# A change to a kernel

A Trainium2 kernel in Tile for eight cores. Each change is traced through the code before it is run; then its result is given, and at the end why.

## The inputs

From the reference program:

~~~python
kernel_name = 'mk_conv_seq_d2_conv_nchw512_r2_33354e'
~~~

The reference program's inputs, by name, type and shape, before any split over the cores:

~~~text
x: bfloat16 [8, 256, 32, 32]
L0_conv_Wq: bfloat16 [32, 256]
L0_conv_bq: bfloat16 [32]
L0_conv_Wk: bfloat16 [32, 256]
L0_conv_bk: bfloat16 [32]
L0_conv_Wv: bfloat16 [256, 256]
L0_conv_bv: bfloat16 [256]
L0_conv_gamma: bfloat16 [1]
L1_conv_norm_w: bfloat16 [256]
L1_conv_norm_b: bfloat16 [256]
L1_conv_q_w: bfloat16 [256, 256]
L1_conv_q_b: bfloat16 [256]
L1_conv_k_w: bfloat16 [256, 256]
L1_conv_k_b: bfloat16 [256]
L1_conv_v_w: bfloat16 [256, 256]
L1_conv_v_b: bfloat16 [256]
L1_conv_proj_w: bfloat16 [256, 256]
L1_conv_proj_b: bfloat16 [256]
~~~

## The kernel

This version passes the check below.

~~~python
from contextlib import ExitStack
import ml_dtypes
import numpy as np
from concourse import mybir
from concourse.kernels.custom_comms.operand import get_peer_info
from concourse.libnrt import ArmIdentity
BF = mybir.dt.bfloat16
F32 = mybir.dt.float32
AF = mybir.ActivationFunctionType
ALU = mybir.AluOpType
AX = mybir.AxisListType
EPS = 1e-5
def input_shard_spec():
    return {"x": (("core_a", "core_b", "hbm"), None, None, None)}
def _consts():
    c = np.zeros((128, 384), np.float32)
    c[:, 0:128] = np.eye(128)
    c[:, 128:256] = np.kron(np.eye(16), np.ones((8, 8))) / 8192.0
    rep = np.zeros((32, 128), np.float32)
    rep[:, 0:32] = np.eye(32)
    rep[:, 64:96] = np.eye(32)
    c[0:32, 256:384] = rep
    return c.astype(ml_dtypes.bfloat16), rep.astype(ml_dtypes.bfloat16)
def _chip(arm):
    base = int(arm) // 8 * 8
    return [ArmIdentity(base + k, n=256) for k in range(8)]
def kernel(tc, ins, outs):
    nc = tc.nc
    out = outs[0]
    ins = {n: t[tuple(slice(None) for _ in t.shape)] for n, t in ins.items()}
    POOL, SP = mybir.EngineType.Pool, mybir.EngineType.SP
    ENG = {mybir.EngineType.PE, mybir.EngineType.Activation, mybir.EngineType.DVE, mybir.EngineType.Pool, mybir.EngineType.SP}
    V, S, T, G = nc.vector, nc.scalar, nc.tensor, nc.gpsimd
    cnp, rnp = _consts()
    cdram = nc.inline_tensor(cnp, name="consts")
    rdram = nc.inline_tensor(rnp, name="repc")
    col = lambda ap: ap.rearrange("(k p) -> p k", p=128)
    with (
        tc.sbuf_pool(name="const", bufs=1) as cp,
        tc.sbuf_pool(name="work", bufs=2) as wp,
        tc.psum_pool(name="ps", bufs=2) as pp,
        tc.manual_schedule(engines=ENG),
        ExitStack() as stack,
    ):
        big = lambda name: pp.tile([128, 2, 512], F32, name=name, tag="big", bufs=3)
        one = lambda name: pp.tile([128, 512], F32, name=name, tag="one", bufs=2)
        wqk = cp.tile([32, 512], BF, name="wqk")
        rep = cp.tile([32, 128], BF, name="rep")
        bqk = cp.tile([32, 2], BF, name="bqk")
        cst = cp.tile([128, 256], BF, name="cst")
        xb = cp.tile([128, 2, 1024], BF, name="xb")
        wv = cp.tile([128, 2, 256], BF, name="wv")
        qw = cp.tile([128, 2, 256], BF, name="qw")
        kw = cp.tile([128, 2, 256], BF, name="kw")
        vw = cp.tile([128, 2, 256], BF, name="vw")
        pw = cp.tile([128, 2, 256], BF, name="pw")
        gam = cp.tile([128, 1], BF, name="gam")
        cols = cp.tile([128, 6, 2], BF, name="cols")
        xv = ins["x"].rearrange("b (k p) h w -> p (b k) (h w)", p=128)
        wrow = lambda n: ins[n].rearrange("(k p) c -> p k c", p=128)
        nc.sync.dma_start(out=xb[:, :, 0:512], in_=xv[:, :, 0:512])
        nc.scalar.dma_start(out=wqk[:, 256:512], in_=ins["L0_conv_Wk"])
        nc.sync.dma_start(out=xb[:, :, 512:1024], in_=xv[:, :, 512:1024])
        nc.gpsimd.dma_start(out=wqk[:, 0:256], in_=ins["L0_conv_Wq"])
        nc.scalar.dma_start(out=rep[:], in_=rdram[:])
        nc.gpsimd.dma_start(out=bqk[:, 0:1], in_=ins["L0_conv_bq"].unsqueeze(1))
        nc.gpsimd.dma_start(out=bqk[:, 1:2], in_=ins["L0_conv_bk"].unsqueeze(1))
        nc.scalar.dma_start(out=cst[:], in_=cdram[:, 0:256])
        nc.sync.dma_start(out=wv[:], in_=wrow("L0_conv_Wv"))
        nc.gpsimd.dma_start(out=gam[:], in_=ins["L0_conv_gamma"].unsqueeze(0).to_broadcast([128, 1]))
        for j, n in enumerate(("L0_conv_bv", "L1_conv_norm_w", "L1_conv_norm_b", "L1_conv_q_b", "L1_conv_v_b", "L1_conv_proj_b")):
            nc.gpsimd.dma_start(out=cols[:, j, :], in_=col(ins[n]))
        for t, n in ((qw, "L1_conv_q_w"), (kw, "L1_conv_k_w"), (pw, "L1_conv_proj_w"), (vw, "L1_conv_v_w")):
            nc.sync.dma_start(out=t[:], in_=wrow(n))
        BV, NW, NB, QB, VB, PB = range(6)
        ident = cst[:, 0:128]
        CH = [(0, 0, 256), (0, 256, 256), (0, 512, 512), (1, 0, 512), (1, 512, 512)]
        NCH = len(CH)
        fin = [cp.tile([128, w], BF, name=f"fin{c}") for c, (_, _, w) in enumerate(CH)]
        recv = [cp.tile([128, 8, w], BF, name=f"recv{c}") for c, (_, _, w) in enumerate(CH)]
        ov = out.rearrange("b (k p) h w -> p b k (h w)", p=128)
        cc = stack.enter_context(tc.collective(replica_groups=[list(range(8))], shared_outs=[r[:] for r in recv], sems=NCH))
        warm = cp.tile([128, 512], BF, name="warm")
        oh = cp.tile([128, 1], F32, name="oh")
        ones = cp.tile([1, 128], BF, name="ones")
        half = cp.tile([128, 2], F32, name="half")
        vT = cp.tile([128, 8, 264], BF, name="vT")
        V.memset(warm[:], 0.0)
        V.memset(oh[:], 0.0)
        V.memset(oh[32:33, :], 1.0)
        V.memset(oh[96:97, :], 1.0)
        V.memset(ones[:], 1.0)
        V.memset(half[:], -0.5)
        V.memset(vT[:, :, 256:257], 1.0)
        def heat(n, w=512):
            pw_ = one("heat")
            for _ in range(n):
                T.matmul(pw_[:, 0:w], warm[:, 0:128], warm[:, 0:w], start=True, stop=True)
        heat(7)
        w2 = cp.tile([128, 4, 128], BF, name="w2")
        bb0 = cp.tile([128, 2], F32, name="bb0")
        psk, psq = one("psk"), one("psq")
        for k in range(2):
            T.matmul(psk[:, k * 128:(k + 1) * 128], wqk[:, 256 + k * 128:256 + (k + 1) * 128], rep[:], start=True, stop=True)
        for k in range(2):
            T.matmul(psq[:, k * 128:(k + 1) * 128], wqk[:, k * 128:(k + 1) * 128], rep[:], start=True, stop=True)
        V.tensor_copy(w2[:, 2:4, :], psk[:, 0:256].rearrange("p (a b) -> p a b", a=2))
        S.copy(w2[:, 0:2, :], psq[:, 0:256].rearrange("p (a b) -> p a b", a=2))
        psb = one("psb")
        T.matmul(psb[:, 0:2], rep[:], bqk[:], start=True, stop=True)
        V.tensor_copy(bb0[:, 0:1], psb[:, 0:1])
        V.tensor_add(bb0[:, 1:2], psb[:, 1:2], oh[:])
        q4 = cp.tile([128, 1024], BF, name="q4")
        k4 = cp.tile([128, 1024], BF, name="k4")
        def project(dst, wi, h):
            for k in range(2):
                T.matmul(dst, w2[:, wi + k, :], xb[:, k, h * 512:(h + 1) * 512], start=k == 0, stop=k == 1)
        pk0, pk1, pq0, pq1 = big("pk0"), big("pk1"), big("pq0"), one("pq1")
        project(pk0[:, 0, :], 2, 0)
        project(pk1[:, 0, :], 2, 1)
        project(pq0[:, 0, :], 0, 0)
        project(pq1[:], 0, 1)
        V.tensor_scalar(k4[:, 0:512], pk0[:, 0, :], bb0[:, 1:2], None, ALU.add)
        S.activation(k4[:, 512:1024], pk1[:, 0, :], AF.Identity, bias=bb0[:, 1:2])
        V.tensor_scalar(q4[:, 0:128], pq0[:, 0, 0:128], bb0[:, 0:1], None, ALU.add)
        V.tensor_scalar(q4[:, 128:512], pq0[:, 0, 128:512], bb0[:, 0:1], None, ALU.add)
        S.activation(q4[:, 512:1024], pq1[:], AF.Identity, bias=bb0[:, 0:1])
        x1 = cp.tile([128, 2, 1024], BF, name="x1")
        negm = cp.tile([128, 8], BF, name="negm")
        sums = cp.tile([128, 4, 2, 2], F32, name="sums")
        gamf = cp.tile([128, 1], F32, name="gamf")
        gbv = cp.tile([128, 2], F32, name="gbv")
        gm = cp.tile([128, 128], F32, name="gm")
        E, P, A, O = {}, {}, {}, {}
        tl = lambda t: slice(t * 128, (t + 1) * 128)
        def scores0(t):
            E[t] = big(f"e{t}")
            for h in range(2):
                r = 64 * h
                T.matmul(E[t][:, h, :], q4[r:r + 64, tl(t)], k4[r:r + 64, h * 512:(h + 1) * 512], start=True, stop=True)
        def rowmax0(t):
            V.tensor_reduce(negm[:, t:t + 1], E[t][:], AX.XY, ALU.max, negate=True)
        def mbcast(t):
            T.matmul(E[t][:, 0, 0:128], negm[:, t:t + 1].to_broadcast([128, 128]), ident, start=True, stop=True)
        def mcopy(t):
            S.copy(q4[32:33, tl(t)], E[t][32:33, 0, 0:128])
            G.tensor_copy(q4[96:97, tl(t)], q4[32:33, tl(t)])
        def scoresT0(t):
            for b in range(4):
                for a in range(2):
                    r = 64 * a
                    T.matmul(E[t][:, a, b * 128:(b + 1) * 128], k4[r:r + 64, tl(a * 4 + b)], q4[r:r + 64, tl(t)], start=True, stop=True)
        def exp0(t, parts=1):
            P[t] = wp.tile([128, 8, 128], BF, name=f"p{t}", tag="pT", bufs=3)
            if parts == 1:
                S.activation(P[t][:], E[t][:].rearrange("p a (b w) -> p (a b) w", b=4), AF.Exp)
            else:
                for a in range(2):
                    S.activation(P[t][:, a * 4:a * 4 + 4, :], E[t][:, a, :].rearrange("p (b w) -> p b w", b=4), AF.Exp)
        def av0(t, lo, hi):
            if lo == 0:
                A[t] = one(f"a{t}")
            for j in range(lo, hi):
                T.matmul(A[t][:, 0:257], P[t][:, j, :], vT[:, j, 0:257], start=j == 0, stop=j == 7)
        def norm0(t, eng):
            rs = wp.tile([128, 1], F32, name="rs", tag="rs", bufs=4)
            O[t] = wp.tile([128, 256], BF, name=f"o{t}", tag="on", bufs=4)
            V.reciprocal(rs[:], A[t][:, 256:257])
            if eng == "S":
                S.activation(O[t][:], A[t][:, 0:256], AF.Identity, scale=rs[:])
            elif eng == "V":
                V.tensor_scalar(O[t][:], A[t][:, 0:256], rs[:], None, ALU.mult)
            else:
                V.tensor_scalar(O[t][:, 0:128], A[t][:, 0:128], rs[:], None, ALU.mult)
                S.activation(O[t][:, 128:256], A[t][:, 128:256], AF.Identity, scale=rs[:])
        def trans0(p):
            for k in range(2):
                for a in range(2):
                    T.matmul(A[2 * p + 1][:, k * 256 + a * 128:k * 256 + (a + 1) * 128], O[2 * p + a][:, k * 128:(k + 1) * 128],
                             ident, start=True, stop=True)
        def resid0(p):
            cs = slice(p * 256, (p + 1) * 256)
            for k in range(2):
                V.scalar_tensor_tensor(x1[:, k, cs], A[2 * p + 1][:, k * 256:(k + 1) * 256], gbv[:, k:k + 1], xb[:, k, cs],
                                       ALU.add, ALU.add, accum_out=sums[:, p, k, 0:1])
        def square0(p):
            cs = slice(p * 256, (p + 1) * 256)
            sq = wp.tile([128, 256], BF, name="sq", tag="sq")
            for k in range(2):
                S.activation(sq[:], x1[:, k, cs], AF.Square, accum_out=sums[:, p, k, 1:2])
        def vals0(jp):
            pv = one("pv")
            for a in range(2):
                j = jp * 2 + a
                for k in range(2):
                    T.matmul(pv[:, a * 256:(a + 1) * 256], xb[:, k, tl(j)], wvT[:, k, :], start=k == 0, stop=k == 1)
            S.copy(vT[:, jp * 2:jp * 2 + 2, 0:256], pv[:].rearrange("p (a b) -> p a b", a=2))
        m1 = cp.tile([128, 2, 256], BF, name="m1")
        pwT = cp.tile([128, 2, 256], BF, name="pwT")
        wpv = cp.tile([128, 2, 256], BF, name="wpv")
        u0 = cp.tile([128, 2], F32, name="u0")
        pbf = cp.tile([128, 2], F32, name="pbf")
        sp2 = lambda ap: ap.rearrange("p (a b) -> p a b", a=2)
        def prep():
            pa = big("pm1")
            for k in range(2):
                for o in range(2):
                    T.matmul(pa[:, 0, k * 256:(k + 1) * 256], qw[:, o, k * 128:(k + 1) * 128], kw[:, o, :], start=o == 0, stop=o == 1)
            for o in range(2):
                for k in range(2):
                    T.matmul(pa[:, 1, k * 256 + o * 128:k * 256 + (o + 1) * 128], pw[:, o, k * 128:(k + 1) * 128], ident, start=True, stop=True)
            V.tensor_copy(pwT[:], sp2(pa[:, 1, :]))
            V.tensor_scalar(m1[:], sp2(pa[:, 0, :]), 1.0 / 16.0, None, ALU.mult)
        def prep2():
            pb = big("pm2")
            for k in range(2):
                for m in range(2):
                    T.matmul(pb[:, 0, k * 256:(k + 1) * 256], vw[:, m, k * 128:(k + 1) * 128], pwT[:, m, :], start=m == 0, stop=m == 1)
            for k in range(2):
                for o in range(2):
                    T.matmul(pb[:, 1, k:k + 1], kw[:, o, k * 128:(k + 1) * 128], cols[:, QB, o:o + 1], start=o == 0, stop=o == 1)
            V.tensor_copy(wpv[:], sp2(pb[:, 0, :]))
            V.tensor_scalar(u0[:], pb[:, 1, 0:2], 1.0 / 16.0, None, ALU.mult)
            V.tensor_copy(pbf[:], cols[:, PB, :])
        scores0(0)
        scores0(1)
        rowmax0(0)
        V.tensor_copy(gamf[:], gam[:])
        wvT = cp.tile([128, 2, 256], BF, name="wvT")
        pst = one("pst")
        for k in range(2):
            for o in range(2):
                T.matmul(pst[:, k * 256 + o * 128:k * 256 + (o + 1) * 128], wv[:, o, k * 128:(k + 1) * 128], ident, start=True, stop=True)
        S.activation(wvT[:], pst[:].rearrange("p (a b) -> p a b", a=2), AF.Identity, scale=gamf[:])
        vals0(0)
        vals0(1)
        G.tensor_copy(gm[:], cst[:, 128:256])
        V.tensor_scalar(gbv[:], cols[:, BV, :], gamf[:], None, ALU.mult)
        for n in range(8):
            mbcast(n)
            mcopy(n)
            if n + 1 < 8:
                rowmax0(n + 1)
            if n >= 1:
                exp0(n - 1)
            if n == 0:
                vals0(2)
                vals0(3)
            pair = (n - 4) // 2 if n >= 4 and n % 2 == 0 else None
            if pair is not None:
                trans0(pair)
            if n >= 2:
                av0(n - 2, 0, 4 if n == 7 else 8)
            scoresT0(n)
            if n == 7:
                av0(n - 2, 4, 8)
            if n >= 2:
                norm0(n - 2, "S")
            if pair is not None:
                resid0(pair)
                square0(pair)
            if n + 2 < 8:
                scores0(n + 2)
            if n == 7:
                prep()
        exp0(7, 2)
        trans0(2)
        av0(6, 0, 8)
        norm0(6, "S")
        resid0(2)
        square0(2)
        prep2()
        av0(7, 0, 8)
        norm0(7, "V")
        heat(4, 128)
        trans0(3)
        resid0(3)
        square0(3)
        heat(10, 128)
        pg = one("pg")
        for p in range(4):
            T.matmul(pg[:, 0:4], gm[:], sums[:, p, :, :], start=p == 0, stop=p == 3)
        pgv = pg[:, 0:4].rearrange("p (k s) -> p k s", k=2)
        msq = cp.tile([128, 2], F32, name="msq")
        nvar = cp.tile([128, 2], F32, name="nvar")
        rstd = cp.tile([128, 2], F32, name="rstd")
        ga = cp.tile([128, 2], F32, name="ga")
        gb = cp.tile([128, 2], BF, name="gb")
        gbh = cp.tile([128, 2], F32, name="gbh")
        uu = cp.tile([128, 2], F32, name="uu")
        uug = cp.tile([128, 2], F32, name="uug")
        ma = cp.tile([128, 2, 256], BF, name="ma")
        va = cp.tile([128, 2, 256], BF, name="va")
        brow = cp.tile([128, 256], BF, name="brow")
        g2 = cp.tile([128, 2, 1024], BF, name="g2")
        heat(8)
        S.activation(msq[:], pgv[:, :, 0], AF.Square)
        V.tensor_sub(nvar[:], pgv[:, :, 1], msq[:])
        V.tensor_scalar(nvar[:], nvar[:], 0.0, EPS, ALU.max, ALU.add)
        G.tensor_tensor(rstd[:], nvar[:], half[:], ALU.pow)
        V.tensor_mul(ga[:], rstd[:], cols[:, NW, :])
        for k in range(2):
            V.tensor_scalar(ma[:, k, :], m1[:, k, :], ga[:, k:k + 1], None, ALU.mult)
        V.tensor_mul(gbh[:], pgv[:, :, 0], ga[:])
        V.tensor_sub(gb[:], cols[:, NB, :], gbh[:])
        for k in range(2):
            V.tensor_scalar(va[:, k, :], wpv[:, k, :], ga[:, k:k + 1], None, ALU.mult)
        vr = cp.tile([128, 8, 256], BF, name="vr")
        vs = cp.tile([128, 8, 256], BF, name="vs")
        pall = cp.tile([128, 8, 1024], BF, name="pall")
        s1 = cp.tile([128, 8], F32, name="s1")
        r1 = cp.tile([128, 8], F32, name="r1")
        nm = cp.tile([128, 8], F32, name="nm")
        F = {}
        def gmm(h, alloc):
            for kk in range(2):
                F[h, kk] = alloc(f"g2p{h}{kk}")
                f = F[h, kk] = F[h, kk][:, 0, :] if alloc is big else F[h, kk][:]
                for k in range(2):
                    T.matmul(f, ma[:, k, kk * 128:(kk + 1) * 128], x1[:, k, h * 512:(h + 1) * 512], start=k == 0, stop=k == 1)
        def gev(h):
            hs = slice(h * 512, (h + 1) * 512)
            V.tensor_scalar(g2[:, 0, hs], F[h, 0], uu[:, 0:1], ga[:, 0:1], ALU.add, ALU.mult)
            S.activation(g2[:, 1, hs], F[h, 1], AF.Identity, scale=ga[:, 1:2], bias=uug[:, 1:2])
        vraw = cp.tile([128, 2, 512], BF, name="vraw")
        bro2 = brow[:].unsqueeze(1).to_broadcast([128, 2, 256])
        def values1(jp):
            pv = one("pv1")
            for a in range(2):
                j = jp * 2 + a
                for k in range(2):
                    T.matmul(pv[:, a * 256:(a + 1) * 256], x1[:, k, tl(j)], va[:, k, :], start=k == 0, stop=k == 1)
            dst = vr[:, jp * 2:jp * 2 + 2, :]
            if jp < 2:
                V.tensor_tensor(dst, sp2(pv[:]), bro2, ALU.add)
            else:
                S.copy(vraw[:, jp - 2, :], pv[:])
                G.tensor_tensor(dst, sp2(vraw[:, jp - 2, :]), bro2, ALU.add)
        E1 = {}
        def scores1(t):
            E1[t] = big(f"f{t}")
            for h in range(2):
                for k in range(2):
                    T.matmul(E1[t][:, h, :], g2[:, k, tl(t)], x1[:, k, h * 512:(h + 1) * 512], start=k == 0, stop=k == 1)
        def rowmax1(t):
            V.tensor_reduce(nm[:, t:t + 1], E1[t][:], AX.XY, ALU.max, negate=True)
        def exp1(t):
            S.activation(pall[:, t, :], E1[t][:].rearrange("p a b -> p (a b)"), AF.Exp, bias=nm[:, t:t + 1], accum_out=s1[:, t:t + 1])
        def scale1(t):
            V.reciprocal(r1[:, t:t + 1], s1[:, t:t + 1])
            if t < 6:
                G.tensor_scalar(vs[:, t, :], vr[:, t, :], r1[:, t:t + 1], 1.0, ALU.mult, ALU.mult)
            else:
                V.tensor_scalar(vs[:, t, :], vr[:, t, :], r1[:, t:t + 1], None, ALU.mult)
        PO = {}
        def av_start(c):
            k, lo, w = CH[c]
            PO[c] = one(f"po{c}")[:, 0:w] if c < 2 else big(f"po{c}")[:, 0, 0:w]
            T.matmul(PO[c], ident, x1[:, k, lo:lo + w], start=True, stop=False)
        def av_mm(c, t):
            k, lo, w = CH[c]
            T.matmul(PO[c], vs[:, t, k * 128:(k + 1) * 128], pall[:, t, lo:lo + w], start=False, stop=t == 7)
        def finish(c):
            k = CH[c][0]
            if c % 2 == 0:
                S.activation(fin[c][:], PO[c], AF.Identity, bias=pbf[:, k:k + 1])
            else:
                V.tensor_scalar(fin[c][:], PO[c], pbf[:, k:k + 1], None, ALU.add)
        gmm(0, big)
        pu = one("pu")
        for k in range(2):
            for o in range(2):
                T.matmul(pu[:, k:k + 1], m1[:, o, k * 128:(k + 1) * 128], gb[:, o:o + 1], start=o == 0, stop=o == 1)
        pbr = one("pbr")
        for k in range(2):
            T.matmul(pbr[:, 0:256], gb[:, k:k + 1].to_broadcast([128, 128]), wpv[:, k, :], start=k == 0, stop=False)
        for m in range(2):
            T.matmul(pbr[:, 0:256], cols[:, VB, m:m + 1].to_broadcast([128, 128]), pwT[:, m, :], start=False, stop=m == 1)
        V.tensor_add(uu[:], pu[:, 0:2], u0[:])
        V.tensor_mul(uug[:], uu[:], ga[:])
        gev(0)
        S.copy(brow[:], pbr[:, 0:256])
        values1(0)
        values1(1)
        scores1(0)
        rowmax1(0)
        scores1(1)
        values1(2)
        values1(3)
        gmm(1, one)
        rowmax1(1)
        exp1(0)
        gev(1)
        scores1(2)
        for t in range(1, 8):
            if t + 1 < 8:
                rowmax1(t + 1)
            exp1(t)
            scale1(t - 1)
            if t + 2 < 8:
                scores1(t + 2)
            if t == 2:
                av_start(0)
                av_start(1)
            if t >= 2:
                av_mm(0, t - 2)
                av_mm(1, t - 2)
        scale1(7)
        for t in (6, 7):
            av_mm(0, t)
            av_mm(1, t)
        finish(0)
        finish(1)
        for c in range(2, NCH):
            av_start(c)
            for t in range(8):
                av_mm(c, t)
            finish(c)
        for arm in tc.SwitchCoreId([POOL, SP], n=256):
            me = arm.logical % 8
            chip = _chip(arm)
            if me == 0:
                inc = sum(bin(get_peer_info(a.pa, arm.pa).peer_dma_mask).count("1") for a in chip if a.logical != arm.logical)
                cc.wait_entry_barrier(synchronizes=[recv[0][:]])
                def own(c):
                    k, lo, w = CH[c]
                    nc.sync.dma_start(out=ov[:, 0, k, lo:lo + w], in_=fin[c][:])
                def remote(c):
                    k, lo, w = CH[c]
                    cc.wait_inc(cc.sems[c], inc, acquire=[recv[c][:]])
                    nc.sync.dma_start(out=ov[:, 1:8, k, lo:lo + w], in_=recv[c][:, 1:8, :])
                for c in range(3):
                    own(c)
                for c in range(NCH):
                    remote(c)
                    if c + 3 < NCH:
                        own(c + 3)
            else:
                dst = next(a for a in chip if a.logical == arm.logical - me).pa
                info = get_peer_info(arm.pa, dst)
                for c in range(NCH):
                    cc.remote_dma(recv[c][:, me, :], fin[c][:], remote_sem=cc.sems[c], pid=info.peer_pid,
                                  routing_id=info.peer_routing_id, dma_engine_mask=info.peer_dma_mask)
~~~

## The check

Each version is built for the chip and then run in the instruction-level simulator with its race detector on. The run must end, and the outputs must be finite and agree with the reference within bounds. A version can fail by a data race, a semaphore race, a deadlock, NaN or inf, wrong values, a read of memory that it has not written, or a refusal by the build. The simulator fills memory that was never written with NaN and refuses most reads of bytes that still belong to an earlier tile. Tile gives a tile its slot at its first write; tiles of one tag take their slots in the order in which the code first writes them, while other ready work may be reordered; a deadlock over slots is found when the kernel is built. The race detector takes semaphore waits and drains, with what follows from them, as order. Queue order serves between TensorE's matmuls and transposes, except in the row-tile case below; on another engine it does not order a compute instruction's write after an earlier compute instruction's read, whatever the distance. It also counts as data races, when nothing orders them, two engines on one PSUM bank and 32-partition quadrant, reads included; two matmuls from different row tiles of one tiling mode into one bank and quadrant; and two Pool instructions in which different Q7 cores both read or both write the same 16 partitions, the cores being counted from each operand's start partition. A wait on an engine's compute instruction covers its earlier compute instructions. Most reads of SBUF or PSUM bytes last written under another tensor's name are refused, padding included.

## Change 1, to the kernel above

~~~diff
--- before.py
+++ after.py
@@ -67,6 +67,14 @@
         nc.gpsimd.dma_start(out=bqk[:, 1:2], in_=ins["L0_conv_bk"].unsqueeze(1))
         nc.scalar.dma_start(out=cst[:], in_=cdram[:, 0:256])
         nc.sync.dma_start(out=wv[:], in_=wrow("L0_conv_Wv"))
+        CH = [(0, 0, 256), (0, 256, 256), (0, 512, 512), (1, 0, 512), (1, 512, 512)]
+        NCH = len(CH)
+        fin = [cp.tile([128, w], BF, name=f"fin{c}") for c, (_, _, w) in enumerate(CH)]
+        recv = [cp.tile([128, 8, w], BF, name=f"recv{c}") for c, (_, _, w) in enumerate(CH)]
+        ov = out.rearrange("b (k p) h w -> p b k (h w)", p=128)
+        cc = stack.enter_context(tc.collective(replica_groups=[list(range(8))], shared_outs=[r[:] for r in recv], sems=NCH))
+        PT = [cp.tile([128, 8, 128], BF, name=f"pt{t}") for t in range(8)]
+        cc.wait_entry_barrier(synchronizes=[t[:] for t in PT])
         nc.gpsimd.dma_start(out=gam[:], in_=ins["L0_conv_gamma"].unsqueeze(0).to_broadcast([128, 1]))
         for j, n in enumerate(("L0_conv_bv", "L1_conv_norm_w", "L1_conv_norm_b", "L1_conv_q_b", "L1_conv_v_b", "L1_conv_proj_b")):
             nc.gpsimd.dma_start(out=cols[:, j, :], in_=col(ins[n]))
@@ -74,29 +82,16 @@
             nc.sync.dma_start(out=t[:], in_=wrow(n))
         BV, NW, NB, QB, VB, PB = range(6)
         ident = cst[:, 0:128]
-        CH = [(0, 0, 256), (0, 256, 256), (0, 512, 512), (1, 0, 512), (1, 512, 512)]
-        NCH = len(CH)
-        fin = [cp.tile([128, w], BF, name=f"fin{c}") for c, (_, _, w) in enumerate(CH)]
-        recv = [cp.tile([128, 8, w], BF, name=f"recv{c}") for c, (_, _, w) in enumerate(CH)]
-        ov = out.rearrange("b (k p) h w -> p b k (h w)", p=128)
-        cc = stack.enter_context(tc.collective(replica_groups=[list(range(8))], shared_outs=[r[:] for r in recv], sems=NCH))
         warm = cp.tile([128, 512], BF, name="warm")
-        oh = cp.tile([128, 1], F32, name="oh")
-        ones = cp.tile([1, 128], BF, name="ones")
         half = cp.tile([128, 2], F32, name="half")
-        vT = cp.tile([128, 8, 264], BF, name="vT")
+        vT = cp.tile([128, 8, 256], BF, name="vT")
         V.memset(warm[:], 0.0)
-        V.memset(oh[:], 0.0)
-        V.memset(oh[32:33, :], 1.0)
-        V.memset(oh[96:97, :], 1.0)
-        V.memset(ones[:], 1.0)
         V.memset(half[:], -0.5)
-        V.memset(vT[:, :, 256:257], 1.0)
         def heat(n, w=512):
             pw_ = one("heat")
             for _ in range(n):
                 T.matmul(pw_[:, 0:w], warm[:, 0:128], warm[:, 0:w], start=True, stop=True)
-        heat(7)
+        heat(8)
         w2 = cp.tile([128, 4, 128], BF, name="w2")
         bb0 = cp.tile([128, 2], F32, name="bb0")
         psk, psq = one("psk"), one("psq")
@@ -108,8 +103,8 @@
         S.copy(w2[:, 0:2, :], psq[:, 0:256].rearrange("p (a b) -> p a b", a=2))
         psb = one("psb")
         T.matmul(psb[:, 0:2], rep[:], bqk[:], start=True, stop=True)
-        V.tensor_copy(bb0[:, 0:1], psb[:, 0:1])
-        V.tensor_add(bb0[:, 1:2], psb[:, 1:2], oh[:])
+        heat(6, 128)
+        V.tensor_copy(bb0[:], psb[:, 0:2])
         q4 = cp.tile([128, 1024], BF, name="q4")
         k4 = cp.tile([128, 1024], BF, name="k4")
         def project(dst, wi, h):
@@ -126,12 +121,14 @@
         V.tensor_scalar(q4[:, 128:512], pq0[:, 0, 128:512], bb0[:, 0:1], None, ALU.add)
         S.activation(q4[:, 512:1024], pq1[:], AF.Identity, bias=bb0[:, 0:1])
         x1 = cp.tile([128, 2, 1024], BF, name="x1")
-        negm = cp.tile([128, 8], BF, name="negm")
-        sums = cp.tile([128, 4, 2, 2], F32, name="sums")
+        negm = cp.tile([128, 8], F32, name="negm")
+        s0 = cp.tile([128, 8], F32, name="s0")
+        r0 = cp.tile([128, 8], F32, name="r0")
+        sums = cp.tile([128, 5, 2, 2], F32, name="sums")
         gamf = cp.tile([128, 1], F32, name="gamf")
         gbv = cp.tile([128, 2], F32, name="gbv")
         gm = cp.tile([128, 128], F32, name="gm")
-        E, P, A, O = {}, {}, {}, {}
+        E, P, PN, A = {}, {}, {}, {}
         tl = lambda t: slice(t * 128, (t + 1) * 128)
         def scores0(t):
             E[t] = big(f"e{t}")
@@ -140,54 +137,43 @@
                 T.matmul(E[t][:, h, :], q4[r:r + 64, tl(t)], k4[r:r + 64, h * 512:(h + 1) * 512], start=True, stop=True)
         def rowmax0(t):
             V.tensor_reduce(negm[:, t:t + 1], E[t][:], AX.XY, ALU.max, negate=True)
-        def mbcast(t):
-            T.matmul(E[t][:, 0, 0:128], negm[:, t:t + 1].to_broadcast([128, 128]), ident, start=True, stop=True)
-        def mcopy(t):
-            S.copy(q4[32:33, tl(t)], E[t][32:33, 0, 0:128])
-            G.tensor_copy(q4[96:97, tl(t)], q4[32:33, tl(t)])
-        def scoresT0(t):
-            for b in range(4):
-                for a in range(2):
-                    r = 64 * a
-                    T.matmul(E[t][:, a, b * 128:(b + 1) * 128], k4[r:r + 64, tl(a * 4 + b)], q4[r:r + 64, tl(t)], start=True, stop=True)
-        def exp0(t, parts=1):
-            P[t] = wp.tile([128, 8, 128], BF, name=f"p{t}", tag="pT", bufs=3)
-            if parts == 1:
-                S.activation(P[t][:], E[t][:].rearrange("p a (b w) -> p (a b) w", b=4), AF.Exp)
-            else:
-                for a in range(2):
-                    S.activation(P[t][:, a * 4:a * 4 + 4, :], E[t][:, a, :].rearrange("p (b w) -> p b w", b=4), AF.Exp)
-        def av0(t, lo, hi):
-            if lo == 0:
-                A[t] = one(f"a{t}")
-            for j in range(lo, hi):
-                T.matmul(A[t][:, 0:257], P[t][:, j, :], vT[:, j, 0:257], start=j == 0, stop=j == 7)
-        def norm0(t, eng):
-            rs = wp.tile([128, 1], F32, name="rs", tag="rs", bufs=4)
-            O[t] = wp.tile([128, 256], BF, name=f"o{t}", tag="on", bufs=4)
-            V.reciprocal(rs[:], A[t][:, 256:257])
-            if eng == "S":
-                S.activation(O[t][:], A[t][:, 0:256], AF.Identity, scale=rs[:])
-            elif eng == "V":
-                V.tensor_scalar(O[t][:], A[t][:, 0:256], rs[:], None, ALU.mult)
-            else:
-                V.tensor_scalar(O[t][:, 0:128], A[t][:, 0:128], rs[:], None, ALU.mult)
-                S.activation(O[t][:, 128:256], A[t][:, 128:256], AF.Identity, scale=rs[:])
-        def trans0(p):
-            for k in range(2):
-                for a in range(2):
-                    T.matmul(A[2 * p + 1][:, k * 256 + a * 128:k * 256 + (a + 1) * 128], O[2 * p + a][:, k * 128:(k + 1) * 128],
-                             ident, start=True, stop=True)
-        def resid0(p):
-            cs = slice(p * 256, (p + 1) * 256)
-            for k in range(2):
-                V.scalar_tensor_tensor(x1[:, k, cs], A[2 * p + 1][:, k * 256:(k + 1) * 256], gbv[:, k:k + 1], xb[:, k, cs],
-                                       ALU.add, ALU.add, accum_out=sums[:, p, k, 0:1])
-        def square0(p):
-            cs = slice(p * 256, (p + 1) * 256)
+        def exp0(t):
+            P[t] = wp.tile([128, 1024], BF, name=f"p{t}", tag="p", bufs=3)
+            S.activation(P[t][:], E[t][:].rearrange("p a b -> p (a b)"), AF.Exp, bias=negm[:, t:t + 1], accum_out=s0[:, t:t + 1])
+        def norm0(t):
+            PN[t] = wp.tile([128, 1024], BF, name=f"pn{t}", tag="pn", bufs=3)
+            V.reciprocal(r0[:, t:t + 1], s0[:, t:t + 1])
+            V.tensor_scalar(PN[t][:], P[t][:], r0[:, t:t + 1], None, ALU.mult)
+        def trans0(t):
+            nc.sync.dma_start_transpose(out=PT[t][:], in_=PN[t][:])
+        def trans0_pe(t, halves):
+            n = 8 // halves
+            for h in range(halves):
+                ptp = pp.tile([128, n, 128], BF, name=f"ptp{t}{h}", tag="big", bufs=3)
+                for j in range(n):
+                    T.transpose(ptp[:, j, :], PN[t][:, tl(h * n + j)], ident)
+                if h == 0:
+                    V.tensor_copy(PT[t][:, 0:n, :], ptp[:])
+                else:
+                    S.copy(PT[t][:, n:8, :], ptp[:])
+        def av0(t):
+            c, a = t // 2, t % 2
+            if a == 0:
+                A[c] = one(f"a{c}")
+            for k in range(2):
+                o = k * 256 + a * 128
+                for j in range(8):
+                    T.matmul(A[c][:, o:o + 128], vT[:, j, k * 128:(k + 1) * 128], PT[t][:, j, :], start=j == 0, stop=j == 7)
+        def resid0(i, c, lo, w):
+            cs = slice(c * 256 + lo, c * 256 + lo + w)
+            for k in range(2):
+                V.scalar_tensor_tensor(x1[:, k, cs], A[c][:, k * 256 + lo:k * 256 + lo + w], gbv[:, k:k + 1], xb[:, k, cs],
+                                       ALU.add, ALU.add, accum_out=sums[:, i, k, 0:1])
+        def square0(i, c, lo, w):
+            cs = slice(c * 256 + lo, c * 256 + lo + w)
             sq = wp.tile([128, 256], BF, name="sq", tag="sq")
             for k in range(2):
-                S.activation(sq[:], x1[:, k, cs], AF.Square, accum_out=sums[:, p, k, 1:2])
+                S.activation(sq[:, 0:w], x1[:, k, cs], AF.Square, accum_out=sums[:, i, k, 1:2])
         def vals0(jp):
             pv = one("pv")
             for a in range(2):
@@ -224,62 +210,61 @@
             V.tensor_copy(pbf[:], cols[:, PB, :])
         scores0(0)
         scores0(1)
+        scores0(2)
+        V.tensor_copy(gamf[:], gam[:])
         rowmax0(0)
-        V.tensor_copy(gamf[:], gam[:])
         wvT = cp.tile([128, 2, 256], BF, name="wvT")
         pst = one("pst")
         for k in range(2):
             for o in range(2):
                 T.matmul(pst[:, k * 256 + o * 128:k * 256 + (o + 1) * 128], wv[:, o, k * 128:(k + 1) * 128], ident, start=True, stop=True)
         S.activation(wvT[:], pst[:].rearrange("p (a b) -> p a b", a=2), AF.Identity, scale=gamf[:])
+        G.tensor_copy(gm[:], cst[:, 128:256])
         vals0(0)
-        vals0(1)
-        G.tensor_copy(gm[:], cst[:, 128:256])
-        V.tensor_scalar(gbv[:], cols[:, BV, :], gamf[:], None, ALU.mult)
         for n in range(8):
-            mbcast(n)
-            mcopy(n)
+            exp0(n)
             if n + 1 < 8:
                 rowmax0(n + 1)
-            if n >= 1:
-                exp0(n - 1)
             if n == 0:
+                V.tensor_scalar(gbv[:], cols[:, BV, :], gamf[:], None, ALU.mult)
+                vals0(1)
                 vals0(2)
+            if n == 1:
                 vals0(3)
-            pair = (n - 4) // 2 if n >= 4 and n % 2 == 0 else None
-            if pair is not None:
-                trans0(pair)
-            if n >= 2:
-                av0(n - 2, 0, 4 if n == 7 else 8)
-            scoresT0(n)
+            if n < 7:
+                norm0(n)
+                if n < 5:
+                    trans0(n)
+            if n + 3 < 8:
+                scores0(n + 3)
+            if n >= 4:
+                av0(n - 4)
+            if n == 6:
+                resid0(0, 0, 0, 256)
+                square0(0, 0, 0, 256)
+                trans0_pe(5, 1)
             if n == 7:
-                av0(n - 2, 4, 8)
-            if n >= 2:
-                norm0(n - 2, "S")
-            if pair is not None:
-                resid0(pair)
-                square0(pair)
-            if n + 2 < 8:
-                scores0(n + 2)
-            if n == 7:
-                prep()
-        exp0(7, 2)
-        trans0(2)
-        av0(6, 0, 8)
-        norm0(6, "S")
-        resid0(2)
-        square0(2)
+                norm0(7)
+                trans0_pe(6, 1)
+        av0(4)
+        resid0(1, 1, 0, 256)
+        trans0_pe(7, 2)
+        av0(5)
+        square0(1, 1, 0, 256)
+        av0(6)
+        resid0(2, 2, 0, 256)
+        av0(7)
+        square0(2, 2, 0, 256)
+        resid0(3, 3, 0, 128)
+        resid0(4, 3, 128, 128)
+        square0(3, 3, 0, 128)
+        square0(4, 3, 128, 128)
+        prep()
         prep2()
-        av0(7, 0, 8)
-        norm0(7, "V")
         heat(4, 128)
-        trans0(3)
-        resid0(3)
-        square0(3)
-        heat(10, 128)
         pg = one("pg")
-        for p in range(4):
-            T.matmul(pg[:, 0:4], gm[:], sums[:, p, :, :], start=p == 0, stop=p == 3)
+        for p in range(5):
+            T.matmul(pg[:, 0:4], gm[:], sums[:, p, :, :], start=p == 0, stop=p == 4)
         pgv = pg[:, 0:4].rearrange("p (k s) -> p k s", k=2)
         msq = cp.tile([128, 2], F32, name="msq")
         nvar = cp.tile([128, 2], F32, name="nvar")
@@ -380,31 +365,32 @@
         V.tensor_mul(uug[:], uu[:], ga[:])
         gev(0)
         S.copy(brow[:], pbr[:, 0:256])
-        values1(0)
-        values1(1)
+        gmm(1, one)
+        gev(1)
         scores1(0)
         rowmax1(0)
         scores1(1)
-        values1(2)
-        values1(3)
-        gmm(1, one)
-        rowmax1(1)
+        values1(0)
         exp1(0)
-        gev(1)
         scores1(2)
         for t in range(1, 8):
             if t + 1 < 8:
-                rowmax1(t + 1)
+                rowmax1(t + 1) if t > 1 else (rowmax1(1), rowmax1(2))
             exp1(t)
+            if t == 1:
+                values1(1)
             scale1(t - 1)
             if t + 2 < 8:
                 scores1(t + 2)
-            if t == 2:
-                av_start(0)
-                av_start(1)
-            if t >= 2:
-                av_mm(0, t - 2)
-                av_mm(1, t - 2)
+            if t == 3:
+                values1(2)
+            if t == 5:
+                values1(3)
+        av_start(0)
+        av_start(1)
+        for t in range(6):
+            av_mm(0, t)
+            av_mm(1, t)
         scale1(7)
         for t in (6, 7):
             av_mm(0, t)
@@ -421,7 +407,6 @@
             chip = _chip(arm)
             if me == 0:
                 inc = sum(bin(get_peer_info(a.pa, arm.pa).peer_dma_mask).count("1") for a in chip if a.logical != arm.logical)
-                cc.wait_entry_barrier(synchronizes=[recv[0][:]])
                 def own(c):
                     k, lo, w = CH[c]
                     nc.sync.dma_start(out=ov[:, 0, k, lo:lo + w], in_=fin[c][:])
~~~

### Trace

1. The hunks in order:
- CH, fin, recv, ov and `cc` move up. Eight `PT` tiles of 2048 bytes are added, and `cc.wait_entry_barrier(synchronizes=[t[:] for t in PT])` now runs on every core.
- `oh`, `ones` and the vT ones column go, vT narrows to 256, and heat grows to 8.
- `heat(6, 128)` (tag "one") follows psb, and bb0 becomes one copy.
- `negm` becomes F32, s0 and r0 appear, and `sums` gets five rows.
- Attention 0 becomes row softmax, then transpose by DMA (t 0–4) or PE (t 5–7, tag "big"), then av0 in channel-by-query form.
- The loop over n and its tail are reordered, and prep moves after them.
- Layer 1 reorders gmm(1), values1, rowmax1 and av_start.
- The barrier inside `me == 0` goes.

2. Removed ones rows. Do rows 32–63 and 96–127 of q4 and k4 now hold rubbish? `rep` has eyes at columns 0:32 and 64:96 and zeros elsewhere, so w2 and psb are zero for the other rows. `V.tensor_copy(bb0[:], psb[:, 0:2])` writes both columns. The contraction over 64 rows at r = 0 or 64 therefore adds zeros. Banks h = 0 and h = 1 keep the two row tiles apart. Closed.

3. Early "one" slots. heat s0, psk s1, psq s0, psb s1, heat s0 (after the S.copy of psq), pq1 s1 (after the bb0 copy), pst s0, pv0 s1 (after q4's second half). Each release sits on V, on S or, for the heat tiles, on TensorE's own earlier matmuls, without depending on a later TensorE instruction. No cycle.

4. "big" slots through the loop. pk0, pk1, pq0, then e0, e1, e2 before the loop. At n=0, e3 needs e0, whose readers are rowmax0(0) and exp0(0), both issued earlier. At n=4, e7 needs e4, read by exp0(4) just before. At n=6, ptp50 needs e5, freed by exp0(5) at n=5. At n=7, ptp60 needs e6. ptp70 needs e7, and ptp71 needs ptp50, freed by V's copy at n=6. pm1 takes ptp60's slot, pm2 takes ptp70's, g2p00 takes ptp71's and g2p01 takes pm1's. Every evacuation precedes its successor on its own queue.

5. Late "one" slots. pv2 and pv3 precede A0 (n=4) and A1 (n=6). A2, at `av0(4)`, needs A0, read by `resid0(0, 0, 0, 256)` at n=6. A3, at `av0(6)`, needs A1, read by `resid0(1, 1, 0, 256)`. Does V reach that line? V first has norm0(7) and the ptp60 copy, and both inputs are issued before av0(4). Then heat needs A2 (resid0(2)), and pg needs A3 (resid0 3 and 4). heat(8), pu and pbr follow; pbr needs pg, last read by the gbh multiply, ahead of gb, which feeds pbr. Closed.

6. SBUF pools. exp0(3) reuses p0 after norm0(0). norm0(3) reuses pn0 after transpose 0. norm0(7) reuses pn4, whose reader is DMA transpose 4. For n<7 norm0(n) is in the loop, and n=7 has its own, so PN 0–7 all exist. Growth is about 16 KiB for PT plus small changes in wp; the large const tiles (recv 32 KiB, pall 16 KiB, PT 16 KiB) stay far below the usable size.

7. Transpose legality. The DMA transpose is issued from SP, on 2-byte data, with 128 partitions and an SBUF destination, as the Trainium skill's DMA page asks. All five use one queue, so no second transposing stream exists. Block j of PN[t] goes to PT[t][:, j, :], keys on partitions. The PE path writes bf16 into PSUM, the input dtype uncast, which the PSUM page allows for transposes; runs of 128 are even and word-aligned, so elements land in place. Eight blocks fill exactly 2048 bytes, one bank. With halves=1, h=0 copies all of PT; with halves=2 it copies 0:4 and 4:8. No block is unwritten.

8. av0. out = vT block transposed times PT block, so [channel, query], written at k*256 + a*128. Resid reads `k*256 + lo` for columns c*256 + lo, which agrees. Each group of eight finishes before the next start in that bank. A later first matmul clears bits, not data, so finished sums survive. vT blocks 0–7 come from vals0(0..3), done by n=1, before av0(0) at n=4. Softmax scale comes from s0 by way of r0.

9. sums. Rows 0–2 cover columns 0–767 and rows 3 and 4 cover 768–895 and 896–1023. Each has both statistics and both k, and pg loops over 5 with stop at 4. The sum is complete. Splitting A3's reads runs after av0(7), so no PE write shares the bank then.

10. Layer 1. gmm(1, one) needs pu (V add) and pbr (S.copy of brow), both earlier. f0, f1 and f2 take the pm2, g2p00 and g2p01 slots, freed by prep2's and gev(0)'s reads. At t=1 both rowmax1(1) and rowmax1(2) run before exp1(1), and scores1(2) precedes them. At t=3 rowmax1(4) reads f4, written at t=2. scale1(2) at t=3 needs values1(1) from t=1, scale1(4) at t=5 needs values1(2) from t=3, and scale1(6) at t=7 needs values1(3) from t=5. PO[0] and PO[1] take the slots of values1(2) and values1(3), already copied to vraw. Closed.

11. Barrier move. Does a sender write into core 0 before it has entered? Each sender's `fin[c]` depends on x1, hence av0, hence PT, whose first writes follow the barrier. On core 0, recv is read only after `cc.wait_inc(..., acquire=[recv[c][:]])`, per chunk. In the earlier form only recv[0] was named by the barrier, while chunks 1–4 relied on that acquire too. Can early senders overlap core 0's transposes? They can, since the barrier only marks entry; the Trainium skill's hang page needs a closed cycle of writers, and here all writes go to core 0, which sends no data. How the builder treats a barrier outside the core switch is not printed.

12. Weighing: no race, slot cycle or missing write was found. The riskiest change is the moved barrier, closed by the dependence of fin on PT and by the acquire in `remote`. The forecast is a pass, with some doubt left for the unprinted collective rules.

Verdict before the run: it passes the check (chance of passing: 75 in 100).

### Result

The version failed with a data race.

~~~text
   bass_rust.RaceCondition: Serialization hazard on a cycle of SEngines: remote DMAs cross links from each SEngine to the next, all can be in flight at once, and on at least one SEngine one of them (A) ends, writing SBUF while a crossbar transpose of its destination core can be in flight, and the next (B) starts while a transpose of its sender can. Only the links on the cycle are listed, as kind (chip's routing id, SEngine)>(chip's routing id, SEngine).
   core 7 > core 0: I-786 (complete once core 0's semaphore $101 >= 24) over Rmtv (0, 3)>(0, 2); A: transpose I-269 (complete once core 0's semaphore $117 >= 32)
   core 1 > core 2: I-137 (complete once core 2's semaphore $255 >= 14) over Rmtv (0, 2)>(0, 3); B: transpose I-269 (complete once core 1's semaphore $117 >= 32)
~~~

## Trying a fix

The message pairs two remote writes closing a cycle of SEngines (0, 3) and (0, 2). A is core 7's I-786, a write into core 0's SBUF, so one of the `cc.remote_dma` sends, while transpose I-269 on core 0 can run. B is core 1's I-137, counted by core 2's $255 >= 14: likely the collective's ready signal. It can still travel when core 1 starts its transposes, because `synchronizes` on PT orders only arriving signals. Step 11 dismissed the cycle, counting only writes to core 0. The added `dma_start_transpose` behind the early `tc.collective` sets it off. A repair must send ready signals after the sender's transposes and payloads after everyone's signals. Entering late behind Pool DMAs that read PT 0-4, and synchronizing `fin`, does both and keeps the DMA transposes.

~~~diff
--- before.py
+++ after.py
@@ -73,7 +73,6 @@
         recv = [cp.tile([128, 8, w], BF, name=f"recv{c}") for c, (_, _, w) in enumerate(CH)]
         ov = out.rearrange("b (k p) h w -> p b k (h w)", p=128)
-        cc = stack.enter_context(tc.collective(replica_groups=[list(range(8))], shared_outs=[r[:] for r in recv], sems=NCH))
         PT = [cp.tile([128, 8, 128], BF, name=f"pt{t}") for t in range(8)]
-        cc.wait_entry_barrier(synchronizes=[t[:] for t in PT])
+        gate = cp.tile([128, 5, 16], BF, name="gate")
         nc.gpsimd.dma_start(out=gam[:], in_=ins["L0_conv_gamma"].unsqueeze(0).to_broadcast([128, 1]))
         for j, n in enumerate(("L0_conv_bv", "L1_conv_norm_w", "L1_conv_norm_b", "L1_conv_q_b", "L1_conv_v_b", "L1_conv_proj_b")):
@@ -260,4 +259,7 @@
         square0(3, 3, 0, 128)
         square0(4, 3, 128, 128)
+        for t in range(5):
+            nc.gpsimd.dma_start(out=gate[:, t, :], in_=PT[t][:, 0, 0:16])
+        cc = stack.enter_context(tc.collective(replica_groups=[list(range(8))], shared_outs=[r[:] for r in recv], sems=NCH))
         prep()
         prep2()
@@ -396,4 +398,5 @@
             av_mm(0, t)
             av_mm(1, t)
+        cc.wait_entry_barrier(synchronizes=[f[:] for f in fin])
         finish(0)
         finish(1)
~~~

Each core's signals should leave only after Pool has waited for its five transposes, and every send reads a `fin` tile first written after all signals arrived, so no remote SBUF write can meet a transpose. The gate costs 160 bytes per partition and five small DMAs. The main doubt is where the collective emits its signals and whether Pool order binds them; a race hidden behind the first message is a second risk. Chance of passing: 66 in 100.

The patched version passed the check.

The run confirms that the printed order satisfies the detector; no chip run was made. The patch cures the fault and keeps the DMA transposes, but adds order. The cause asks for "payloads after everyone's signals" as well, yet signals behind their sender's transposes already remove B. Against this fault, holding `fin` on every core for the barrier is therefore extra, so the "must" above asks for more than the rule does, and early signalling is given up. What emits I-137 rests on unprinted lines.

## Why change 1 failed

The Trainium skill's hang page gives the deciding rule: on a cycle of SEngines, at least one SEngine must both receive a write into SBUF on a core that transposes and send a write, data or semaphore, from a core that transposes. Before the change no crossbar transpose existed, so the collective's signals could not raise this fault.

The check calls this a race; the page describes a hard DMA hang on trn2, under a working model, so a chip could hang (not run).

The trace in hindsight. Step 11 failed. It granted that early senders "can" overlap core 0's transposes, then closed with "here all writes go to core 0, which sends no data". The hang page counts semaphore writes too, and it has a cycle of SEngines, not only of cores, in which every link of a route counts. Reading `tc.collective` ahead of `trans0`, and asking when a core's own signals land, would have shown the danger.

Step 12 repeats the error: the dependence of `fin` on `PT` orders a sender's data after its own transposes, and the acquire orders only core 0's accesses to `recv`; neither orders the signals. Step 7 checked for a second transposing stream and did not set the transposes against remote traffic. The patched version puts the Pool DMAs that read `PT` ahead of the collective, which supplies the order that these steps did not look for.

Step 5 has a harmless slip: recounting tag "one", `pu` takes the slot of `pg`, and `pbr` takes that of `heat(8)`. `pu` reads `gb`, which already follows the last read of `pg`.

To carry over. When a change adds DMA transposes to a kernel with remote traffic, or moves a collective's entry ahead of them, count barrier signals as remote writes. Where the routes can close a cycle of cores or SEngines, check whether a core's outgoing signals and data are kept apart from its own transposes: an entry wait covers arrivals, not the landing of a core's own signal. On a cycle of SEngines it is also enough to keep every arriving SBUF write apart from its receiver's transposes.
